# A change to a kernel

A Trainium2 kernel in raw Bass. Each change is traced through the code before it is run; then its result is given, and at the end why.

## The inputs

The reference program's inputs, by name, type and shape:

~~~text
x: float32 [8, 1024, 64]
adj: float32 [8, 1024, 1024]
nodemask: bool [8, 1024]
L0_gnn_W1: float32 [64, 128]
L0_gnn_b1: float32 [128]
L0_gnn_W2: float32 [128, 64]
L0_gnn_b2: float32 [64]
~~~

## The kernel

This version passes the check below. Parts that the changes do not touch are left out, as marked.

~~~python
import concourse.bass as bass
from concourse import mybir
from contextlib import ExitStack
FP32 = mybir.dt.float32
FP16 = mybir.dt.float16
BF16 = mybir.dt.bfloat16
I32 = mybir.dt.int32
ALU = mybir.AluOpType
ACT = mybir.ActivationFunctionType
AX = mybir.AxisListType
NETWORKS = {
    3: [(0, 2), (0, 1), (1, 2)],
    4: [(0, 2), (1, 3), (0, 1), (2, 3), (1, 2)],
    5: [(0, 3), (1, 4), (0, 2), (1, 3), (0, 1), (2, 4), (1, 2), (3, 4), (2, 3)],
# ... lines 15 to 20 stand in the diff
         (3, 12), (13, 14), (4, 8), (7, 11), (1, 2), (1, 4), (7, 13), (2, 8), (11, 14), (2, 4), (5, 6),
         (9, 10), (11, 13), (3, 8), (7, 12), (6, 8), (10, 12), (3, 5), (7, 9), (3, 4), (5, 6), (7, 8),
# ... lines 23 to 26 left out
def network_steps(slots, spares):
    wanted = set(range(top_rank(slots) + 1))
    kept = []
    wires = min(n for n in NETWORKS if n >= slots)
# ... lines 31 to 35 left out
    at = list(range(slots))
    free = list(range(slots, slots + spares))
# ... lines 38 to 55 left out
def quantile_gnn(nc, x, adj, nodemask, W1, b1, W2, b2, out):
    B, N, C = x.shape
    H = W1.shape[1]
    P = 128
    T = N // P
    NT = B * T
    BIG = 1e30
    LIST, SHORT = 16, 8
    FOLD = 4
# ... lines 65 to 67 left out
    PAIRS = T // 2
# ... lines 69 to 71 left out
    TOPS = 16
    RANKS = 12
    CH = 1
    NRING = 4
    NSIGN = 12
    NY = 2
    NB = 4
    UP = 4096.0
# ... lines 80 to 86 stand in the diff
             ("list", 6), ("list", 7), ("sort", 2), ("sort", 3)]
    group_of = {b: (g, i) for g, bs in enumerate(GROUPS) for i, b in enumerate(bs)}
# ... lines 89 to 96 stand in the diff
        at = HALF * (g % 2)
        for k in range(NK):
            slots, spares, n = class_shape(g, k)
            size = (slots + 1 + spares) * n * C
            need = max([i + 1 for i, (a, z) in enumerate(taken_parts) if a < at + size and at < z], default=0)
# ... lines 102 to 109 stand in the diff
        col, fill = 0, 0
        for k in range(NK):
# ... lines 112 to 114 left out
            fill, col = fill + n, col + n
            assert fill <= T
            if k in CUTS[g]:
                n_chunk, fill = n_chunk + 1, 0
# ... lines 119 to 125 stand in the diff
        if kind == "list":
# ... lines 127 to 129 left out
    uses.append(("finish", GROUPS[-1][0]))
    use_of = {u: i for i, u in enumerate(uses)}
# ... lines 132 to 138 stand in the diff
    ctx = ExitStack()
    with ctx:
        def sb(name, shape, dt):
            return ctx.enter_context(nc.sbuf_tensor(name, shape, dt))
        def sem(name):
            return ctx.enter_context(nc.semaphore(name))
# ... lines 145 to 148 left out
        arena = sb("arena", [P, ARENA], FP32)
        top_hot = sb("top_hot", [P, FOLD, T, P], FP16)
        recm = sb("recm", [P, 2, T, RW], FP16)
        h_low = sb("h_low", [P, 2, T, 2, C], BF16)
        res = sb("res", [P, T, C], FP32)
# ... lines 154 to 160 stand in the diff
        h1_sb = sb("h1_sb", [H, 2, HALF_N], FP32)
        yb = sb("yb", [P, NY, T, C], FP32)
        xr = sb("xr", [P, NY, T, C], FP32)
        acc = sb("acc", [P, NT], FP32)
        accc = sb("accc", [P, T], FP32)
        dcol = sb("dcol", [P, T, DEG], FP16)
# ... lines 167 to 172 stand in the diff
        ent_bit = sb("ent_bit", [P, FOLD, T, SHORT], I32)
        cand = sb("cand", [P, T, FOLD, SHORT], FP32)
# ... lines 175 to 180 left out
        top_list = sb("top_list", [P, 4, LIST], FP32)
        top_tmp = sb("top_tmp", [P, LIST], FP32)
# ... lines 183 to 189 stand in the diff
        ksum = sb("ksum", [P, T], FP32)
        keep = sb("keep", [P, T, 3, SHORT], FP32)
        kept = sb("kept", [P, T, SHORT], FP32)
        lists = sb("lists", [P, T, LIST], FP32)
# ... lines 194 to 196 left out
        flags = sb("flags", [P, B, 4, T], FP32)
# ... lines 198 to 201 left out
        scale = sb("scale", [P, NT], FP32)
        shift = sb("shift", [P, NT], FP32)
        ident = sb("ident", [P, P], FP32)
# ... lines 205 to 207 left out
        ones_h = sb("ones_h", [P, P], FP16)
# ... lines 209 to 222 stand in the diff
        b2s = sb("b2s", [1, HT * C], FP32)
# ... lines 224 to 226 left out
        padrow = sb("padrow", [1, C], FP32)
        root = sb("root", [P, 1], FP32)
        ps = ctx.enter_context(nc.psum_tensor("ps", [P, 8, 512], FP32))
        fold_ps = ps[:, 0:2, :].rearrange("p a (s n) -> p a s n", n=NF)
        moved_ps = ps[:, 2:4, 0:4 * RW].rearrange("p a (r w) -> p a r w", w=RW)
        pos_ps = ps[:, 2, 4 * RW:4 * RW + T * DEG].rearrange("p (t k) -> p t k", t=T)
        all_ps = ps[:, (PAIRS + 1) % 2, 0:3 * TOPS].rearrange("p (a k) -> p a k", a=3)
# ... lines 234 to 244 left out
        g_at = 3 * T * N // 2
        g_ones = arena[:, g_at:g_at + N // 2].bitcast(BF16)
        g_flip = arena[:, g_at + N // 2:g_at + N].bitcast(BF16)
# ... lines 248 to 256 stand in the diff
        oT_ps = h1_ps[0:C, :]
        y_ps = ps[:, 6, :].rearrange("p (t c) -> p t c", t=T)
        def wires(g, k):
            slots, spares, n = class_shape(g, k)
            a = places[g, k][0]
            return arena[:, a:a + (slots + 1 + spares) * n * C].rearrange(
                "p (s t c) -> p s t c", s=slots + 1 + spares, t=n)
# ... lines 264 to 267 left out
        pad_out = [sem(f"pad_out{b}") for b in range(B)]
        pool_step = sem("pool_step")
        consts_made = sem("consts_made")
# ... lines 271 to 275 left out
        folded = sem("folded")
# ... lines 277 to 286 left out
        spread_ready = sem("spread_ready")
        idx_ready = sem("idx_ready")
# ... lines 289 to 291 left out
        weights_ready = sem("weights_ready")
# ... lines 293 to 300 left out
        table_stored = [sem(f"table_stored{b}") for b in range(B)]
        rows_stored = sem("rows_stored")
        gathered = {(g, k): sem(f"gathered{g}_{k}") for g in range(len(GROUPS)) for k in range(NK)}
        sorted_ready = sem("sorted_ready")
        weighed = sem("weighed")
        summed = sem("summed")
        part_out = sem("part_out")
        part_less = sem("part_less")
        turned = sem("turned")
        late_hot_ready = sem("late_hot_ready")
        turned_out = sem("turned_out")
        hidden = sem("hidden")
# ... lines 313 to 346 left out
        g_fin_ready = sem("g_fin_ready")
# ... lines 348 to 354 stand in the diff
            return top_rank(CLASSES[k][2] + 1) + 1
# ... lines 356 to 359 left out
        def half_no(b, half):
            return 2 * finish_order.index(b) + half
# ... lines 362 to 370 stand in the diff
            if use == 0:
                return
            kind, b = uses[use - 1]
# ... lines 374 to 386 left out
        def _(sp):
            sp.dma_start(xh[:, 0:T, :], x_t[:, 0:T, :]).then_inc(x_in, 16)
            def load_adj(c):
                if c >= NRING:
                    sp.wait_ge(signed, (c - NRING + 1) * CH)
# ... lines 392 to 395 left out
            sp.dma_start(mask8[:, :], nodemask.rearrange("b (t p) -> (b t) p", p=P)).then_inc(small_in, 16)
            sp.dma_start(w1s[0:C, :], W1).then_inc(small_in, 16)
            sp.dma_start(w1s[C:2 * C, :], W1).then_inc(small_in, 16)
            sp.dma_start(b1s[:, :], b1.rearrange("(h a) -> h a", a=1)).then_inc(small_in, 16)
            sp.dma_start(w2s[:, :], W2).then_inc(small_in, 16)
            for i in range(HT):
                sp.dma_start(b2s[:, i * C:(i + 1) * C], b2.rearrange("(a c) -> a c", a=1)).then_inc(small_in, 16)
            sp.wait_ge(pads_made, 1)
            def reload_x(b):
                n = finish_order.index(b)
                if n >= NY:
                    sp.wait_ge(fin_ready, n - NY + 1)
                sp.dma_start(xr[:, n % NY, :, :], x_t[:, b * T:(b + 1) * T, :]).then_inc(xr_in[n % NY], 16)
            def store(b):
                n = finish_order.index(b)
                sp.wait_ge(fin_ready, n + 1)
                sp.dma_start(out_t[:, b * T:(b + 1) * T, :], yb[:, n % NY, :, :]).then_inc(out_done[n % NY], 16)
            def store_half(b, half):
                n = finish_order.index(b)
                cut = slice(half * HT, (half + 1) * HT)
                sp.wait_ge(fin_ready, half_no(b, half) - halves_before_group(LATE) + finish_order.index(GROUPS[LATE][0]) + 1)
                sp.dma_start(out_t[:, b * T + half * HT:b * T + (half + 1) * HT, :],
                             yb[:, n % NY, cut, :]).then_inc(out_done[n % NY], 16)
            for c in range(NRING, NT // CH):
                if c == T // CH + NRING:
                    sp.wait_ge(x_in, 16)
                    sp.dma_start(xh[:, T:NT, :], x_t[:, T:NT, :]).then_inc(x_in, 16)
                if c == (NT - T // 2) // CH:
                    for b in GROUPS[0]:
                        reload_x(b)
                    for b in GROUPS[0]:
                        store(b)
# ... lines 428 to 434 stand in the diff
                for b in bs:
# ... lines 436 to 441 left out
            with sp.If(general_taken(sp) > 0):
                sp.wait_ge(all_stored, 1)
                with sp.Fori(0, B) as b:
                    sp.dma_start(g_h, h_rows_t[:, bass.ds(b * T, T), :]).then_inc(g_h_in, 16)
                    sp.dma_start(g_x, x_t[:, bass.ds(b * T, T), :]).then_inc(g_h_in, 16)
                    for i in range(T):
                        sp.wait_ge(g_adj_used, b * T + i + 1)
                        sp.dma_start(g_adj, adj_t[:, bass.ds(b * T + i, 1), :].rearrange(
                            "p t n -> p (t n)")).then_inc(g_adj_in, 16)
                    sp.wait_ge(g_hT_out, b + 1)
                    sp.dma_start(h_turned[bass.ds(b, 1), :, :].rearrange("b c n -> c (b n)"),
                                 g_oT).then_inc(g_hT_stored, 16)
                    sp.wait_ge(g_hT_stored, 16 * (b + 1))
                    sp.sem_inc(g_passed, 1)
                    with sp.Fori(0, C) as c:
                        sp.wait_ge(g_chan_done, b * C + c + 1)
                        sp.dma_start(g_row, h_turned[bass.ds(b, 1), bass.ds(c, 1), :].rearrange(
                            "b c n -> (b c) n").partition_broadcast(P)).then_inc(g_row_in, 16)
                    sp.wait_ge(g_fin_ready, b + 1)
                    sp.dma_start(out_t[:, bass.ds(b * T, T), :], g_fin).then_inc(g_out_done, 16)
                    sp.wait_ge(g_out_done, 16 * (b + 1))
                    sp.sem_inc(g_passed, 1)
        @block.gpsimd
        def _(pool):
            pool.memset(eyes[:, :, :], 0.0).then_inc(pool_step, 1)
            pool.memset(key_rows[:, :, :], 0.0).then_inc(pool_step, 1)
# ... lines 468 to 483 stand in the diff
            pool.affine_select(out=tri[:, :], in_=tri[:, :], compare_op=ALU.is_ge, fill=0.0, base=0,
                               pattern=[[-1, P]], channel_multiplier=1).then_inc(consts_made, 1)
# ... lines 486 to 492 left out
            pool.affine_select(out=ident[:, :], in_=ident[:, :], compare_op=ALU.not_equal, fill=1.0, base=0,
# ... lines 494 to 501 stand in the diff
                pool.memset(taushare[:, q:q + 1], tau * share)
# ... lines 503 to 536 stand in the diff
            tally = {}
            def note(ins, s=None):
                s = dve_step if s is None else s
                tally[id(s)] = tally.get(id(s), 0) + 1
                ins.then_inc(s, 1)
                return s, tally[id(s)]
            def step(ins, s=None):
                dve.wait_ge(*note(ins, s))
            def over(ap, shape):
                return ap.unsqueeze(2).to_broadcast(shape)
# ... lines 547 to 575 left out
            def top_entries(b, i):
                u = unit_no(b, i)
                dve.wait_ge(folded, u + 1)
# ... lines 579 to 604 left out
            def list_rows(b, hot_made):
                s = b % 2
                cut = slice(b * T, (b + 1) * T)
                dve.wait_ge(*hot_made)
# ... lines 609 to 614 stand in the diff
                    hot = make_hot(use, t, posd[:, t:t + 1])
                dve.wait_ge(*hot)
# ... lines 617 to 639 left out
            def list_top(b):
                u = unit_no(b, PAIRS)
                fold = fold_ps[:, u % 2, 0, :]
                dve.wait_ge(folded, u + 1)
# ... lines 644 to 660 left out
                skip, two = place[:, 1:2], place[:, 2:3]
                step(nc.vector.tensor_scalar(skip, m, 11.0, 6.0, ALU.is_ge, ALU.mult))
# ... lines 663 to 681 stand in the diff
                removed = all_ps[:, 1:3, :].rearrange("p a k -> p (a k)").unsqueeze(1).to_broadcast(full)
                step(nc.vector.tensor_tensor(hit[:, :, :], over(own, full), removed, ALU.is_equal))
# ... lines 684 to 697 left out
                note(nc.vector.tensor_reduce(kept[:, :, :], keep[:, :, :, :].rearrange("p t a e -> p t e a"),
                                             axis=AX.X, op=ALU.min))
# ... lines 700 to 705 left out
                step(nc.vector.tensor_tensor(lists[:, 1:T, 0:SHORT], kept[:, 1:T, :], srec[:, b, 1:T, 0:SHORT],
                                             ALU.mult))
                if b >= NB:
# ... lines 709 to 715 stand in the diff
                step(nc.vector.tensor_reduce(count[:, :], present[:, :, :], axis=AX.X, op=ALU.add))
                step(nc.vector.tensor_tensor(pos3[:, :, :], over(count[:, :], [P, T, 3]),
                                             taushare[:, :].unsqueeze(1).to_broadcast([P, T, 3]), ALU.mult))
                shape = [P, T, 3, RANKS]
                note(nc.vector.tensor_tensor(dist[:, :, :, :], kshare[:, :, :].unsqueeze(1).to_broadcast(shape),
                                             pos3[:, :, :].unsqueeze(3).to_broadcast(shape), ALU.subtract), dist_ready)
            def weights(b):
# ... lines 723 to 731 stand in the diff
                dve.wait_ge(self_in, GROUPS[g][-1] + 1)
                layers, _ = network_steps(slots + 1, spares)
                last = None
# ... lines 735 to 742 stand in the diff
                    for sa, sb_, mn, mx in layer:
                        if mn is not None:
                            mins.append(note(nc.vector.tensor_tensor(G[:, mn, :, :], G[:, sa, :, :], G[:, sb_, :, :],
                                                                     ALU.min)))
                            last = mins[-1]
                        else:
                            mins.append(None)
                    for j, (sa, sb_, mn, mx) in enumerate(layer):
                        if mx is not None:
                            if mins[j]:
                                dve.wait_ge(*mins[j])
                            last = note(nc.vector.tensor_tensor(G[:, mx, :, :], G[:, sa, :, :], G[:, sb_, :, :],
                                                                ALU.max), sorted_ready if (depth, j) == ends else None)
                assert (depth, j) == ends or not any(mx is not None for *_, mx in layers[-1])
            def back_order(b):
                use = use_of["finish", b]
                hot_user_done(dve, use)
                for t in range(T):
                    make_hot(use, t, srec[:, b, t, R_OWN:R_OWN + 1])
            def late_order(b):
                dve.wait_ge(folded, unit_no(B - 1, PAIRS + 1) + 1)
# ... lines 764 to 781 left out
            def finish(b):
                at = finish_order.index(b) % NY
                dve.wait_ge(y_out, half_no(b, 1) + 1)
                dve.wait_ge(xr_in[at], 16 * (finish_order.index(b) // NY + 1))
                note(nc.vector.tensor_tensor(yb[:, at, :, :], yb[:, at, :, :], xr[:, at, :, :], ALU.add), fin_ready)
# ... lines 787 to 888 left out
            note(nc.vector.memset(root[:, :], 1.0), below_made)
# ... lines 890 to 896 stand in the diff
            scale_and_shift(0)
            dve.wait_ge(consts_made, CONSTS)
            unweighted, coded = [], {}
            for n, (kind, i) in enumerate(STEPS):
# ... lines 901 to 915 left out
                back = GROUPS[i - 1] if i >= 1 else []
                if i == LATE:
                    dve.wait_ge(flag_sum, 1)
                    note(nc.vector.tensor_scalar(taken[:, :], flag_ps, 0.0, None, ALU.is_gt), flag_ready)
# ... lines 920 to 938 stand in the diff
                    finish_half(b, half)
# ... lines 940 to 942 left out
        def _(act):
            def sign(t):
                c = t // CH
                act.wait_ge(adj_in[c % NRING], 16 * (c // NRING + 1))
                if t >= NSIGN:
                    act.wait_ge(folded, unit_no((t - NSIGN) // T, PAIRS) + 1)
# ... lines 949 to 958 left out
            def normalise(b):
                cut = slice(b * T, (b + 1) * T)
                act.wait_ge(shift_ready, b + 1)
                for i in range(T):
                    t = b * T + i
# ... lines 964 to 970 stand in the diff
                if b >= 2:
                    act.wait_ge(rec_moved, b - 1)
                act.activation(recm[:, b % 2, :, R_H:RW], xh[:, b * T:(b + 1) * T, :], ACT.Copy,
                               scale=UP).then_inc(high_ready, 1)
            def mid_part(b):
# ... lines 976 to 978 left out
                act.activation(h_low[:, b % 2, :, 0, :], res[:, :, :], ACT.Copy).then_inc(mid_ready, 1)
            def sorted_records(b):
                act.wait_ge(rec_moved, b + 1)
                act.activation(srec[:, b, :, :].rearrange("p (a r) w -> p a r w", a=2),
                               moved_ps[:, :, :, 0:R_H], ACT.Copy).then_inc(srec_in, 1)
# ... lines 984 to 1001 stand in the diff
                    last = act.activation(tent[:, :, q, :], dist[:, :, q, :], ACT.Relu, bias=share3[:, q:q + 1],
                                          scale=-1.0)
                last.then_inc(tents_ready, 1)
            def weigh(g, k):
                r0, nt, slots, spares = CLASSES[k]
# ... lines 1007 to 1016 stand in the diff
                    last.then_inc(weighed, 1)
            def split_sums(g, k):
                c, fill, _, ends = chunks[g, k]
# ... lines 1020 to 1026 left out
                bank = ps[:, 4 + c % 2, 0:(z - a) * C].rearrange("p (t c) -> p t c", c=C)
                act.wait_ge(summed, class_no(g, k) + 1)
                for part in range(3):
                    if part:
                        act.wait_ge(part_less, 2 * c + part)
                    act.activation(parts[:, a:z, part * C:(part + 1) * C], bank,
                                   ACT.Copy).then_inc(part_out, 1)
            def turned_half(j, bank):
                act.wait_ge(turned, j + 1)
                if j >= 2:
                    act.wait_ge(hidden, j - 1)
                act.activation(o_sb[:, j % 2, :], bank, ACT.Copy).then_inc(turned_out, 1)
# ... lines 1039 to 1112 left out
        def _(pe):
# ... lines 1114 to 1172 left out
            def tell_all(b):
# ... lines 1174 to 1180 stand in the diff
                n = class_shape(g, k)[2]
                bank = ps[:, 4 + c % 2, 0:(fill + n) * C].rearrange("p (t c) -> p t c", c=C)
                _, where = network_steps(slots + 1, spares)
                G = wires(g, k)
                if first and c >= 2:
                    pe.wait_ge(part_out, 3 * (c - 1))
# ... lines 1187 to 1191 left out
                if ends:
                    z = columns[g, k] + n
                    for part in range(2):
                        pe.wait_ge(part_out, 3 * c + part + 1)
                        nc.tensor.matmul(bank, minus[:, :], parts[:, z - fill - n:z, part * C:(part + 1) * C],
# ... lines 1197 to 1211 stand in the diff
            def hide(j):
# ... lines 1213 to 1222 left out
            def whole_batch(b):
                g, i = group_of[b]
                tiles = [at for k in range(NK) for at in tiles_of(g, k, i)]
                js = [half_no(b, 0), half_no(b, 1)]
                pe.wait_ge(hot_ready, T * (use_of["finish", b] + 1))
                pe.wait_ge(part_out, 3 * chunks_through[g])
                for half, j in enumerate(js):
                    if j >= 2:
                        pe.wait_ge(y_out, j - 1)
                    turn(ps[:, 6 + j % 2, :], onehot, b, half, tiles, True, True)
# ... lines 1233 to 1235 left out
                    to_y(j, ps[:, 6 + j % 2, :])
            def turn_late(k, half_list):
                c = chunks[LATE, k][0]
                pe.wait_ge(part_out, 3 * (c + 1))
                pe.wait_ge(flag_ready, 1)
                ks = [j for j in range(NK) if chunks[LATE, j][0] == c]
                for b, half in half_list:
                    i = group_of[b][1]
                    if i == 0:
                        hot = onehot
                        pe.wait_ge(hot_ready, T * (use_of["finish", b] + 1))
                    else:
                        hot = signs
# ... lines 1249 to 1264 left out
            pe.wait_ge(consts_made, FOLD_CONSTS)
            ahead = {}
            for n, (kind, i) in enumerate(STEPS):
                if kind == "list":
# ... lines 1269 to 1271 left out
                    if i == 0:
                        pe.wait_ge(consts_made, CONSTS)
# ... lines 1274 to 1380 left out
~~~

## The check

Each version is built for the chip and then run in the instruction-level simulator with its race detector on. The run must end, and the outputs must be finite and agree with the reference within bounds. A version can fail by a data race, a semaphore race, a deadlock, NaN or inf, wrong values, a read of memory that it has not written, or a refusal by the build. The simulator fills memory that was never written with NaN and refuses most reads of bytes that still belong to an earlier tile.

## Change 1, to the kernel above

~~~diff
--- before.py
+++ after.py
@@ -15,6 +15,8 @@
     6: [(0, 5), (1, 3), (2, 4), (1, 2), (3, 4), (0, 3), (2, 5), (0, 1), (2, 3), (4, 5), (1, 2), (3, 4)],
     8: [(0, 2), (1, 3), (4, 6), (5, 7), (0, 4), (1, 5), (2, 6), (3, 7), (0, 1), (2, 3), (4, 5), (6, 7),
         (2, 4), (3, 5), (1, 4), (3, 6), (1, 2), (3, 4), (5, 6)],
+    9: [(0, 3), (1, 7), (2, 5), (4, 8), (0, 7), (2, 4), (3, 8), (5, 6), (0, 2), (1, 3), (4, 5), (7, 8), (1, 4), (3, 6),
+        (5, 7), (0, 1), (2, 4), (3, 5), (6, 8), (2, 3), (4, 5), (6, 7), (1, 2), (3, 4), (5, 6)],
     16: [(0, 1), (2, 3), (4, 5), (6, 7), (8, 9), (10, 11), (12, 13), (14, 15), (0, 2), (1, 3), (4, 6), (5, 7),
          (8, 10), (9, 11), (12, 14), (13, 15), (0, 4), (1, 5), (2, 6), (3, 7), (8, 12), (9, 13), (10, 14),
          (11, 15), (0, 8), (1, 9), (2, 10), (3, 11), (4, 12), (5, 13), (6, 14), (7, 15), (5, 10), (6, 9),
@@ -80,7 +82,8 @@
     TAUS = [(0.25, 0.25), (0.5, 0.5), (0.75, 0.25)]
     R_OWN, R_DEG, R_MASK, R_H = SHORT, SHORT + 1, SHORT + 2, SHORT + 3
     RW = R_H + C
-    CLASSES = [(0, 1, 14, 3), (1, 1, 7, 2), (2, 2, 5, 2), (5, 2, 3, 2), (4, 1, 4, 2), (7, 1, 2, 1)]
+    CLASSES = [(0, 1, 14, 3), (0, 1, 8, 3), (1, 1, 7, 2), (2, 2, 5, 2), (5, 2, 3, 2), (4, 1, 4, 2), (7, 1, 2, 1)]
+    LOW, HIGH = 0, 1
     NK = len(CLASSES)
     GROUPS = [[0, 1], [2, 3], [4, 5], [6, 7]]
     STEPS = [("list", 0), ("list", 1), ("list", 2), ("list", 3), ("sort", 0), ("list", 4), ("list", 5), ("sort", 1),
@@ -89,8 +92,19 @@
     finish_order = [b for bs in GROUPS for b in bs]
     def class_shape(g, k):
         r0, nt, slots, spares = CLASSES[k]
-        return slots, spares, nt * len(GROUPS[g])
-    HALF = max(sum((slots + 1 + spares) * nt for _, nt, slots, spares in CLASSES) * len(bs) for bs in GROUPS) * C
+        return slots, spares, 1 if k in (LOW, HIGH) else nt * len(GROUPS[g])
+    def rows_of(i, k):
+        a = 64 * ((i + k) % 2)
+        return slice(a, a + 64)
+    def pieces(k, i):
+        r0, nt, _, _ = CLASSES[k]
+        if k in (LOW, HIGH):
+            return [(0, 0, rows_of(i, k))]
+        return [(r0 + t, t * 2 + i, slice(0, P)) for t in range(nt)]
+    def top_rows(b):
+        a = 64 * group_of[b][1]
+        return slice(a, a + TOPS)
+    HALF = sum((slots + 1 + spares) * n for slots, spares, n in (class_shape(0, k) for k in range(NK))) * C
     ARENA = 2 * HALF
     places, taken_parts = {}, []
     for g in range(len(GROUPS)):
@@ -102,8 +116,8 @@
             places[g, k] = (at, need)
             taken_parts.append((at, at + size))
             at += size
-    CUTS = {g: (2, 5) for g in range(len(GROUPS))}
-    CUTS[len(GROUPS) - 1] = (1, 2, 3, 4, 5)
+    CUTS = {g: (3, 6) for g in range(len(GROUPS))}
+    CUTS[len(GROUPS) - 1] = (2, 3, 4, 5, 6)
     chunks, columns = {}, {}
     n_chunk = 0
     for g in range(len(GROUPS)):
@@ -119,7 +133,7 @@
         assert fill == 0
     chunks_through = {g: max(chunks[g, k][0] for k in range(NK)) + 1 for g in range(len(GROUPS))}
     LATE = len(GROUPS) - 1
-    CODED = 3
+    CODED = 4
     GC = T * max(len(bs) for bs in GROUPS)
     uses = []
     for kind, i in STEPS:
@@ -132,7 +146,12 @@
     x_t = x.rearrange("b (t p) c -> p (b t) c", p=P)
     out_t = out.rearrange("b (t p) c -> p (b t) c", p=P)
     adj_t = adj.rearrange("b (t p) j -> p (b t) j", p=P)
-    tables = [nc.dram_tensor(f"table{b}", [N + 1, C], FP32, kind="Internal").ap() for b in range(B)]
+    tables = [nc.dram_tensor(f"table{g}", [2 * (N + 1), C], FP32, kind="Internal").ap() for g in range(len(GROUPS))]
+    def table_row(b, row):
+        return group_of[b][1] * (N + 1) + row
+    def table_of(b, row, n):
+        a = table_row(b, row)
+        return tables[group_of[b][0]][a:a + n, :]
     h_rows = nc.dram_tensor("h_rows", [B * N, C], FP32, kind="Internal").ap()
     h_rows_t = h_rows.rearrange("(t p) c -> p t c", p=P)
     h_turned = nc.dram_tensor("h_turned", [B, C, N], FP32, kind="Internal").ap()
@@ -154,7 +173,9 @@
         parts = sb("parts", [P, GC, 3 * C], BF16)
         srec = sb("srec", [P, B, T, R_H], FP32)
         nidx = sb("nidx", [P, NB, T, LIST], I32)
+        ntop = sb("ntop", [P, 2, 2, LIST], I32)
         wgt = sb("wgt", [P, NB, T, RANKS], FP32)
+        wtop = sb("wtop", [P, 2, 2, RANKS], FP32)
         dist = sb("dist", [P, T, 3, RANKS], FP32)
         tent = sb("tent", [P, T, 3, RANKS], FP32)
         o_sb = sb("o_sb", [P, 2, HALF_N], FP32)
@@ -167,6 +188,7 @@
         less = sb("less", [P, T, DEG], FP16)
         ptmp = sb("ptmp", [P, T, DEG], FP32)
         posd = sb("posd", [P, T], FP32)
+        swap = sb("swap", [P, 2, T], FP32)
         ent = sb("ent", [P, T, SHORT], FP32)
         ent_int = sb("ent_int", [P, T, SHORT], I32)
         ent_key = sb("ent_key", [P, T, SHORT], I32)
@@ -183,7 +205,7 @@
         gone = sb("gone", [P, 2, LIST], FP32)
         place = sb("place", [P, 4], FP32)
         remv = sb("remv", [P, 3], FP32)
-        spread = sb("spread", [TOPS, 3, TOPS], FP32)
+        spread = sb("spread", [P, 3, TOPS], FP32)
         hit = sb("hit", [P, T, 2 * TOPS], FP32)
         kill = sb("kill", [P, T, 3], FP32)
         kmax = sb("kmax", [P, T], FP32)
@@ -209,14 +231,14 @@
         key_rows = sb("key_rows", [2, 2, NF], FP16)
         descend = sb("descend", [P, N], FP16)
         codes = sb("codes", [P, DEG], FP32)
-        caps = sb("caps", [P, T], FP32)
+        caps = sb("caps", [P, 2, T], FP32)
         kk = sb("kk", [P, LIST], FP32)
         kshare = sb("kshare", [P, 3, RANKS], FP32)
         taushare = sb("taushare", [P, 3], FP32)
         share3 = sb("share3", [P, 3], FP32)
-        beyond = sb("beyond", [P, 1], FP32)
+        beyond = sb("beyond", [P, 2], FP32)
         below = sb("below", [P, 1], FP32)
-        ones_f = sb("ones_f", [TOPS, P], FP32)
+        ones_f = sb("ones_f", [P, P], FP32)
         w1s = sb("w1s", [2 * C, H], FP32)
         b1s = sb("b1s", [H, 1], FP32)
         w2s = sb("w2s", [H, C], FP32)
@@ -248,9 +270,10 @@
         g_ident = arena[:, g_at + N:g_at + N + P // 2].bitcast(BF16)
         g_off = arena[:, g_at + N + P // 2:g_at + N + P].bitcast(BF16)
         g_small = arena[:, g_at + N + P:g_at + N + P + 512]
-        g_rest = arena[:, g_at + N + P + 512:g_at + N + P + 512 + 5 * T * C].rearrange(
-            "p (a t c) -> p a t c", a=5, t=T)
-        g_h, g_agg, g_fin, g_fin2, g_x = [g_rest[:, i, :, :] for i in range(5)]
+        g_rest = arena[:, g_at + N + P + 512:g_at + N + P + 512 + 4 * T * C].rearrange(
+            "p (a t c) -> p a t c", a=4, t=T)
+        g_h, g_agg, g_fin, g_fin2 = [g_rest[:, i, :, :] for i in range(4)]
+        g_x = xr[:, 0, :, :]
         flip_ps = ps[:, 0, :].bitcast(BF16)
         count_ps = [ps[:, 2 * i:2 * i + 2, :].rearrange("p a n -> p (a n)") for i in range(2)]
         h1_ps = ps[:, 4:6, :].rearrange("p a n -> p (a n)")
@@ -348,7 +371,7 @@
         g_out_done = sem("g_out_done")
         g_passed = sem("g_passed")
         SMALL = 16 * (5 + HT)
-        FOLD_CONSTS, CONSTS = FOLD + 1, FOLD + 6
+        FOLD_CONSTS, CONSTS = FOLD + 1, FOLD + 5
         def class_no(g, k):
             return g * NK + k
         def ranks_of(k):
@@ -362,9 +385,7 @@
         def halves_before_group(g):
             return 2 * sum(len(GROUPS[j]) for j in range(g))
         def tiles_of(g, k, i):
-            r0, nt, _, _ = CLASSES[k]
-            nb = len(GROUPS[g])
-            return [(r0 + t, columns[g, k] + t * nb + i) for t in range(nt)]
+            return [(r, columns[g, k] + col, rows) for r, col, rows in pieces(k, i)]
         def stores_before(n):
             return 16 * (n // NY)
         def hot_user_done(eng, use):
@@ -428,7 +449,7 @@
                 load_adj(c)
                 if c >= T // CH and c % 2 == 0 and c // 2 - T // 2 < B:
                     b = c // 2 - T // 2
-                    sp.dma_start(tables[b][N:N + 1, :], padrow[:, :]).then_inc(pad_out[b], 16)
+                    sp.dma_start(table_of(b, N, 1), padrow[:, :]).then_inc(pad_out[b], 16)
             for bs in GROUPS[1:-1]:
                 for b in bs:
                     reload_x(b)
@@ -468,16 +489,15 @@
             pool.memset(tri[:, :], 1.0).then_inc(pool_step, 1)
             pool.memset(ident[:, :], 0.0).then_inc(pool_step, 1)
             pool.memset(minus[:, :], 0.0).then_inc(pool_step, 1)
-            pool.memset(beyond[:, :], 1.0).then_inc(pool_step, 1)
             pool.memset(ones_h[:, :], 1.0)
-            pool.wait_ge(pool_step, 6)
+            pool.wait_ge(pool_step, 5)
             for q in range(FOLD):
                 pool.affine_select(out=eyes[:, q, :], in_=eyes[:, q, :], compare_op=ALU.not_equal,
                                    fill=float(512 << q), base=0, pattern=[[-1, P]],
                                    channel_multiplier=1).then_inc(consts_made, 1)
             pool.iota(key_rows[0:1, :, :], [[0, 2], [-1, NF]], base=NF, channel_multiplier=0,
                       allow_small_or_imprecise_dtypes=True).then_inc(pool_step, 1)
-            pool.wait_ge(pool_step, 7)
+            pool.wait_ge(pool_step, 6)
             pool.affine_select(out=key_rows[:, :, :], in_=key_rows[:, :, :], compare_op=ALU.is_equal,
                                fill=float(512 * ((1 << FOLD) - 1)), base=0, pattern=[[0, 2], [0, NF]],
                                channel_multiplier=1).then_inc(consts_made, 1)
@@ -494,8 +514,6 @@
                                pattern=[[-1, P]], channel_multiplier=1).then_inc(consts_made, 1)
             pool.affine_select(out=minus[:, :], in_=minus[:, :], compare_op=ALU.not_equal, fill=-1.0, base=0,
                                pattern=[[-1, P]], channel_multiplier=1).then_inc(consts_made, 1)
-            pool.affine_select(out=beyond[:, :], in_=beyond[:, :], compare_op=ALU.is_ge, fill=0.0, base=-TOPS,
-                               pattern=[[0, 1]], channel_multiplier=1).then_inc(consts_made, 1)
             pool.iota(kk[:, :], [[1, LIST]], base=1, channel_multiplier=0,
                       allow_small_or_imprecise_dtypes=True)
             for q, (tau, share) in enumerate(TAUS):
@@ -503,34 +521,40 @@
                 pool.memset(share3[:, q:q + 1], share)
                 pool.iota(kshare[:, q, :], [[1, RANKS]], base=0, channel_multiplier=0,
                           allow_small_or_imprecise_dtypes=True).then_inc(pool_step, 1)
-            pool.wait_ge(pool_step, 10)
+            pool.wait_ge(pool_step, 9)
             for q, (tau, share) in enumerate(TAUS):
                 pool.tensor_scalar(kshare[:, q, :], kshare[:, q, :], share, None, ALU.mult)
-            for r0, nt, slots, _ in CLASSES:
-                cap = LIST if r0 == 0 else slots
-                pool.memset(caps[:, r0:r0 + nt], float(2 * cap - N))
             pool.memset(ones_f[:, :], 1.0).then_inc(consts_made, 1)
             def gather(g, k, i):
                 r0, nt, slots, _ = CLASSES[k]
-                b = GROUPS[g][i]
-                for r in range(nt):
+                for t in range(1 if i is None else nt):
                     for s in range(slots):
+                        if i is None:
+                            to, idx = wires(g, k)[:, s, 0, :], ntop[:, g % 2, k, s:s + 1]
+                        else:
+                            to, idx = wires(g, k)[:, s, 2 * t + i, :], nidx[:, GROUPS[g][i] % NB, r0 + t, s:s + 1]
                         pool.indirect_dma_start(
-                            out=wires(g, k)[:, s, r * len(GROUPS[g]) + i, :], out_offset=None,
-                            in_=tables[b][:, :],
-                            in_offset=bass.IndirectOffsetOnAxis(ap=nidx[:, b % NB, r0 + r, s:s + 1], axis=0),
-                            bounds_check=N, oob_is_err=False).then_inc(gathered[g, k], 16)
+                            out=to, out_offset=None, in_=tables[g][:, :],
+                            in_offset=bass.IndirectOffsetOnAxis(ap=idx, axis=0),
+                            bounds_check=2 * N + 1, oob_is_err=False).then_inc(gathered[g, k], 16)
             for g, bs in enumerate(GROUPS):
-                turns = [(k, i) for i in range(len(bs)) for k in range(NK)]
+                whole = [k for k in range(NK) if k not in (LOW, HIGH)]
+                turns = [(LOW, None), (HIGH, None)]
                 if g:
-                    turns.sort()
-                for n, (k, i) in enumerate(turns):
-                    if i == 0 and places[g, k][1]:
+                    turns += [(k, i) for k in whole for i in range(2)]
+                else:
+                    turns = [(k, 0) for k in whole] + turns + [(k, 1) for k in whole]
+                free, there = set(), set()
+                for k, i in turns:
+                    if places[g, k][1] and k not in free:
                         pool.wait_ge(summed, places[g, k][1])
-                    if n == [j for _, j in turns].index(i):
-                        pool.wait_ge(idx_ready, bs[i] + 1)
-                        pool.wait_ge(table_stored[bs[i]], 16)
-                        pool.wait_ge(pad_out[bs[i]], 16)
+                    free.add(k)
+                    for b in bs if i is None else [bs[i]]:
+                        if b not in there:
+                            pool.wait_ge(idx_ready, 3 * (b + 1))
+                            pool.wait_ge(table_stored[b], 16)
+                            pool.wait_ge(pad_out[b], 16)
+                        there.add(b)
                     gather(g, k, i)
         @block.vector
         def _(dve):
@@ -609,6 +633,12 @@
                 dve.wait_ge(counted, b + 1)
                 step(nc.vector.tensor_tensor(ptmp[:, :, :], dcol[:, :, :], pos_ps, ALU.mult))
                 step(nc.vector.tensor_reduce(posd[:, :], ptmp[:, :, :], axis=AX.X, op=ALU.add))
+                if group_of[b][1]:
+                    note(nc.vector.tensor_scalar(swap[:, 0, :], posd[:, :], float(N - P + 1), 64.0, ALU.is_ge, ALU.mult))
+                    step(nc.vector.tensor_scalar(swap[:, 1, :], posd[:, :], float(N - P // 2 + 1), 128.0,
+                                                 ALU.is_ge, ALU.mult))
+                    step(nc.vector.tensor_tensor(swap[:, 0, :], swap[:, 0, :], swap[:, 1, :], ALU.subtract))
+                    step(nc.vector.tensor_tensor(posd[:, :], posd[:, :], swap[:, 0, :], ALU.add))
                 use = use_of["list", b]
                 hot_user_done(dve, use)
                 for t in range(T):
@@ -663,19 +693,21 @@
                 step(nc.vector.scalar_tensor_tensor(skip, m, 13.0, skip, ALU.is_ge, ALU.add))
                 step(nc.vector.scalar_tensor_tensor(skip, m, 15.0, skip, ALU.is_ge, ALU.add))
                 step(nc.vector.tensor_tensor(skip, skip, srec[:, b, 0, R_MASK:R_MASK + 1], ALU.mult))
-                note(nc.vector.tensor_tensor(flags[:, b, 3, 1:2], skip, beyond[:, :], ALU.mult))
+                note(nc.vector.tensor_tensor(flags[:, b, 3, 1:2], skip, beyond[:, group_of[b][1]:group_of[b][1] + 1], ALU.mult))
                 step(nc.vector.tensor_scalar(two, skip, 2.0, None, ALU.mult))
                 note(nc.vector.scalar_tensor_tensor(gone[:, 0, :], kk[:, :], skip, L0, ALU.is_equal, ALU.mult))
                 note(nc.vector.tensor_scalar(remv[:, 0:1], own, 2048.0, None, ALU.add))
                 step(nc.vector.scalar_tensor_tensor(gone[:, 1, :], kk[:, :], two, L0, ALU.is_equal, ALU.mult))
                 step(nc.vector.tensor_reduce(remv[:, 1:3], gone[:, :, :], axis=AX.X, op=ALU.add))
-                note(nc.vector.tensor_tensor(spread[:, :, :], ident[0:TOPS, 0:TOPS].unsqueeze(1).to_broadcast(
-                    [TOPS, 3, TOPS]), over(remv[0:TOPS, :], [TOPS, 3, TOPS]), ALU.mult), spread_ready)
+                tops = top_rows(b)
+                note(nc.vector.tensor_tensor(spread[tops, :, :], ident[tops, tops].unsqueeze(1).to_broadcast(
+                    [TOPS, 3, TOPS]), over(remv[tops, :], [TOPS, 3, TOPS]), ALU.mult), spread_ready)
                 step(nc.vector.tensor_tensor(top_list[:, 1, :], L0, gone[:, 0, :], ALU.subtract))
                 step(nc.vector.tensor_tensor(top_list[:, 2, :], top_list[:, 1, :], gone[:, 1, :], ALU.subtract))
             def list_sorted(b):
                 own = srec[:, b, :, R_OWN]
-                note(nc.vector.tensor_tensor(flags[:, b, 0, :], srec[:, b, :, R_DEG], caps[:, :], ALU.subtract))
+                note(nc.vector.tensor_tensor(flags[:, b, 0, :], srec[:, b, :, R_DEG], caps[:, group_of[b][1], :],
+                                             ALU.subtract))
                 note(nc.vector.tensor_copy(kill[:, :, 0], own))
                 dve.wait_ge(folded, unit_no(b, PAIRS + 1) + 1)
                 full = [P, T, 2 * TOPS]
@@ -709,7 +741,13 @@
                     old_g, _ = group_of[b - NB]
                     for k in range(NK):
                         dve.wait_ge(gathered[old_g, k], 16 * CLASSES[k][2] * class_shape(old_g, k)[2])
-                note(nc.vector.tensor_scalar(nidx[:, b % NB, :, :], lists[:, :, :], -1.0, float(N), ALU.mult, ALU.add),
+                g, i = group_of[b]
+                fill = float(table_row(b, N))
+                for k in (LOW, HIGH):
+                    rows = rows_of(i, k)
+                    note(nc.vector.tensor_scalar(ntop[rows, g % 2, k, :], lists[rows, 0, :], -1.0, fill,
+                                                 ALU.mult, ALU.add), idx_ready)
+                note(nc.vector.tensor_scalar(nidx[:, b % NB, :, :], lists[:, :, :], -1.0, fill, ALU.mult, ALU.add),
                      idx_ready)
                 note(nc.vector.tensor_copy(flags[:, b, 3, 0:1], lists[:, 0, CLASSES[0][2]:CLASSES[0][2] + 1]))
                 step(nc.vector.tensor_scalar(present[:, :, :], lists[:, :, :], 0.0, None, ALU.is_gt))
@@ -723,9 +761,14 @@
                 dve.wait_ge(tents_ready, b + 1)
                 if b >= NB:
                     dve.wait_ge(weighed, ranks_before(group_of[b - NB][0] + 1, 0))
+                g, i = group_of[b]
+                for k in (LOW, HIGH):
+                    rows = rows_of(i, k)
+                    note(nc.vector.tensor_reduce(wtop[rows, g % 2, k, :], tent[rows, 0, :, :].rearrange("p q k -> p k q"),
+                                                 axis=AX.X, op=ALU.add), weights_ready)
                 note(nc.vector.tensor_reduce(wgt[:, b % NB, :, :], tent[:, :, :, :].rearrange("p t q k -> p t k q"),
                                              axis=AX.X, op=ALU.add), weights_ready)
-            def sort_class(g, k, between=None, at=None):
+            def sort_class(g, k):
                 slots, spares, n = class_shape(g, k)
                 G = wires(g, k)
                 dve.wait_ge(gathered[g, k], 16 * slots * n)
@@ -735,8 +778,6 @@
                 ends = [(i, j) for i, layer in enumerate(layers) for j, (_, _, _, mx) in enumerate(layer)
                         if mx is not None][-1]
                 for depth, layer in enumerate(layers):
-                    if depth == at:
-                        between()
                     if last:
                         dve.wait_ge(*last)
                     mins = []
@@ -890,7 +931,16 @@
             note(nc.vector.memset(padrow[:, :], BIG), pads_made)
             note(nc.vector.memset(lists[:, :, :], 0.0))
             note(nc.vector.memset(below[:, :], -1.17549435e-38), below_made)
+            note(nc.vector.memset(beyond[:, :], 1.0))
+            for k, (r0, nt, slots, _) in enumerate(CLASSES):
+                cap = LIST if k == LOW else slots
+                for i in range(2):
+                    rows = rows_of(i, k) if k in (LOW, HIGH) else slice(0, P)
+                    note(nc.vector.memset(caps[rows, i, r0:r0 + nt], float(2 * cap - N)))
             step(nc.vector.memset(flags[:, :, :, :], 0.0))
+            for i in range(2):
+                rows = top_rows(GROUPS[0][i])
+                step(nc.vector.memset(beyond[rows, i:i + 1], 0.0))
             statistics(0)
             dve.wait_ge(small_in, SMALL)
             note(nc.vector.tensor_copy(maskr[:, :], mask8[:, :]), mask_float)
@@ -920,19 +970,17 @@
                 for k in range(NK):
                     if k == CODED and n + 1 < len(STEPS) and STEPS[n + 1][0] == "list":
                         coded[STEPS[n + 1][1]] = code_degrees(STEPS[n + 1][1])
-                    if k == 0 and back:
-                        back_order(back[0])
-                        sort_class(i, k, lambda: back_order(back[1]), 9)
-                    else:
-                        sort_class(i, k)
+                    if k < len(back):
+                        back_order(back[k])
+                    sort_class(i, k)
                     for b in unweighted:
                         weights(b)
                     unweighted = []
-                    if k < len(back):
-                        finish(back[k])
-                    if i == LATE and k == 0:
+                    if 1 <= k <= len(back):
+                        finish(back[k - 1])
+                    if i == LATE and k == 1:
                         late_order(GROUPS[LATE][1])
-                    if i == LATE and k == 1:
+                    if i == LATE and k == 2:
                         back_order(GROUPS[LATE][0])
             for b in GROUPS[LATE]:
                 for half in range(2):
@@ -964,7 +1012,7 @@
                     act.activation(xh[:, t, :], xh[:, t, :], ACT.Relu, bias=shift[:, t:t + 1],
                                    scale=scale[:, t:t + 1]).then_inc(h_ready, 1)
                 act.wait_ge(h_ready, (b + 1) * T)
-                act.dma_start(tables[b][0:N, :].rearrange("(t p) c -> p t c", p=P),
+                act.dma_start(table_of(b, 0, N).rearrange("(t p) c -> p t c", p=P),
                               xh[:, cut, :]).then_inc(table_stored[b], 16)
                 act.dma_start(h_rows_t[:, cut, :], xh[:, cut, :]).then_inc(rows_stored, 16)
             def high_part(b):
@@ -984,18 +1032,22 @@
             def own_values(b):
                 act.wait_ge(self_moved, b + 1)
                 g, i = group_of[b]
-                nb = len(GROUPS[g])
                 for k, (r0, nt, slots, _) in enumerate(CLASSES):
                     if places[g, k][1]:
                         act.wait_ge(summed, places[g, k][1])
-                    to = wires(g, k)[:, slots, :, :].rearrange("p (r b) c -> p r b c", b=nb)
+                    if k in (LOW, HIGH):
+                        rows = rows_of(i, k)
+                        last = act.activation(wires(g, k)[rows, slots, 0, :], moved_ps[rows, 0, 0, R_H:RW], ACT.Copy,
+                                              scale=1.0 / UP)
+                        continue
+                    to = wires(g, k)[:, slots, :, :].rearrange("p (r b) c -> p r b c", b=2)
                     last = act.activation(to[:, :, i, :], moved_ps[:, r0 // 4, r0 % 4:r0 % 4 + nt, R_H:RW], ACT.Copy,
                                           scale=1.0 / UP)
                 last.then_inc(self_in, 1)
             def tents(b):
                 act.wait_ge(dist_ready, b + 1)
                 if b >= 1:
-                    act.wait_ge(weights_ready, b)
+                    act.wait_ge(weights_ready, 3 * b)
                 act.activation(dist[:, :, :, :], dist[:, :, :, :], ACT.Abs).then_inc(tent_step, 1)
                 act.wait_ge(tent_step, b + 1)
                 for q in range(3):
@@ -1007,10 +1059,13 @@
                 bs = GROUPS[g]
                 _, where = network_steps(slots + 1, spares)
                 G = wires(g, k)
-                act.wait_ge(weights_ready, bs[-1] + 1)
+                act.wait_ge(weights_ready, 3 * (bs[-1] + 1))
                 act.wait_ge(sorted_ready, class_no(g, k) + 1)
                 for r in range(ranks_of(k)):
-                    for t in range(nt):
+                    if k in (LOW, HIGH):
+                        col = G[:, where[r], 0, :]
+                        last = act.activation(col, col, ACT.Copy, scale=wtop[:, g % 2, k, r:r + 1])
+                    for t in range(0 if k in (LOW, HIGH) else nt):
                         for i, b in enumerate(bs):
                             col = G[:, where[r], t * len(bs) + i, :]
                             last = act.activation(col, col, ACT.Copy, scale=wgt[:, b % NB, r0 + t, r:r + 1])
@@ -1174,7 +1229,7 @@
                 pe.wait_ge(consts_made, CONSTS)
                 pe.wait_ge(spread_ready, b + 1)
                 pe.wait_ge(fold_free, unit_no(b, PAIRS + 1) - 1)
-                nc.tensor.matmul(all_ps, ones_f[:, :], spread[:, :, :], start=True, stop=True).then_inc(folded, 1)
+                nc.tensor.matmul(all_ps, ones_f[top_rows(b), :], spread[top_rows(b), :, :], start=True, stop=True).then_inc(folded, 1)
             def sum_class(g, k):
                 r0, nt, slots, spares = CLASSES[k]
                 c, fill, first, ends = chunks[g, k]
@@ -1197,15 +1252,15 @@
                                          start=False, stop=part == 1, skip_group_check=True).then_inc(part_less, 1)
             def turn(bank, hot, b, half, tiles, first, ends):
                 cols = slice(half * HALF_N, (half + 1) * HALF_N)
-                for n, (r, col) in enumerate(tiles):
-                    nc.tensor.matmul(bank, parts[:, col, 0:2 * C], hot[:, r, cols],
+                for n, (r, col, rows) in enumerate(tiles):
+                    nc.tensor.matmul(bank, parts[rows, col, 0:2 * C], hot[rows, r, cols],
                                      start=first and n == 0, stop=False, skip_group_check=True)
                 if first:
                     for i in range(HT):
                         nc.tensor.matmul(bank[0:C, i * P:(i + 1) * P], xh[:, b * T + half * HT + i, :], ident[:, :],
                                          start=False, stop=False, skip_group_check=True)
-                for n, (r, col) in enumerate(tiles):
-                    last = nc.tensor.matmul(bank[0:C, :], parts[:, col, 2 * C:3 * C], hot[:, r, cols],
+                for n, (r, col, rows) in enumerate(tiles):
+                    last = nc.tensor.matmul(bank[0:C, :], parts[rows, col, 2 * C:3 * C], hot[rows, r, cols],
                                             start=False, stop=ends and n == len(tiles) - 1, skip_group_check=True)
                 if ends:
                     last.then_inc(turned, 1)
~~~

### Trace

1. Hunks in order.
- A 9-wire network is added.
- CLASSES goes from 6 to 7 entries. Tile 0 splits into LOW (14 slots) and HIGH (8 slots), one column each per group.
- `rows_of`, `pieces`, `top_rows`, HALF, CUTS and CODED change.
- DRAM tables are per group, `[2*(N+1), C]`.
- New tiles are `ntop`, `wtop` and `swap`. `caps`, `beyond`, `spread` and `ones_f` are reshaped.
- `g_x` moves from the arena to `xr[:, 0]`.
- CONSTS drops to FOLD+5, and `pool_step` waits drop to 5, 6 and 9.
- Gathers are reordered, and `idx_ready` and `weights_ready` become 3 per batch.
- `list_rows` swaps `posd`. `back_order` and `finish` move between classes.
- `own_values`, `tell_all` and `turn` use partition slices.

2. Geometry. The views give T = 8, C = 64, N = 1024. Columns per group are 1, 1, 2, 4, 4, 2, 2, which is 16 = GC. CUTS (3, 6) give fills 1+1+2+4 = 8 and 4+2+2 = 8. The last group fills 4, 4, 4, 2, 2. `assert fill <= T` and `assert fill == 0` hold, and chunk numbering matches `class_shape`.

3. Arena. The wires are 18 + 12 + 20 + 32 + 24 + 14 + 8 = 128, so HALF = 8192 and ARENA = 16384 floats. `g_at` = 12288, plus 1024 + 128 + 512 + 2048, ends at 16000. Five arrays would end at 16512, which explains why `g_x` left. `xr[:, 0]` has shape [P, T, C], and its load sits behind `sp.wait_ge(all_stored, 1)`. Ordinary finishes read `xr` before their stores. A later trip loads after `g_out_done`. The arena shrinks by 3072 bytes and the new tiles are smaller, so space closes.

4. Network of 9. The seven layers hold 4+4+4+3+4+3+3 = 25 comparators and match the known 25-comparator sorter. The last layer is (1,2), (3,4), (5,6), whose outputs are low ranks wanted for a 0.75 quantile of 9. With 3 spares a layer of 4 must be split. The 8-wire class already has layers of 4 with 2 spares, so the scheduling splits layers by free slots. Its lines are left out. The final `assert` looks satisfied, since (5,6) keeps its max.

5. Constants. `pool_step` counts eyes, key_rows, tri, ident and minus = 5, the iota = 6, and three kshare = 9. `consts_made` counts 4 eyes, key_rows, tri, ident, minus and ones_f = 9 = FOLD + 5. `beyond` and `caps` now come from Vector notes. `step(nc.vector.memset(flags...))` waits for all of them before `beyond[rows, i:i+1]` is zeroed, so that overwrite is ordered. `caps` rows for i=0 are LOW 0:64 and HIGH 64:128, and for i=1 they are reversed. All 128 rows are written.

6. Swap. With `descend` running down from N, position j corresponds to posd = N − j, if the name and the constants are read so. Positions 0..63 have posd ≥ N−63 and get +64 −128 = −64, moving to 64..127. Positions 64..127 get +64, moving to 0..63. The first write is a note, and the following `step` waits on a later count of the same semaphore, so both halves are complete before the subtract. `R_OWN` travels with the record, so `back_order` stays right under any row permutation.

7. Top rows. For i=1 the sixteen highest degrees lie in rows 64:80. `ident[64:80, 64:80]` is a diagonal block, and `remv[64:80]` and `spread[64:80]` start in the same quadrant. The matmul takes `ones_f` and `spread` at 64 with K=16, and 64 is a legal row start. `beyond[:, 1]` is zero exactly there.

8. Indices. `fill` is 1024 for i=0 and 2049 for i=1, which are the pad rows, and `bounds_check=2 * N + 1` admits 2049. `ntop` LOW receives 0:64 from i=0 and 64:128 from i=1, and HIGH the reverse, so every partition is written before a gather that waits for both batches. Gather increments are LOW 14, HIGH 8, and whole classes slots*nt*2. These equal `16 * slots * n` over 16.

9. Reuse. `ntop[g % 2]` of group 0 is rewritten by b=4 only after `gathered[old_g, k]` is full for every k. `wtop` waits for `weighed` through the old group. `tents` waits `3 * b` for all three reductions of the previous batch, and `weigh` waits `3 * (bs[-1] + 1)`. Pool waits `3 * (b + 1)`. The increments come from one strict FIFO engine, so these counts have one meaning.

10. Does group 0 read a table still being written? Its first turns are `(k, 0)` for whole classes. Besides `idx_ready`, they wait only for `table_stored[0]` and `pad_out[0]`, while `in_=tables[g][:, :]` spans both batches. ACT's store to rows 1025..2048 may be in flight. The actual indices of batch 0 are at most 1024, since `fill` is 1024 and list values are non-negative, so the bytes moved are disjoint. By bytes this closes. A detector that charges a gather with its entire source pattern would report a race here, and the Trainium skill does not say how it counts. This remains the largest doubt.

11. Partition-sliced turning. For i=0, LOW uses rows 0:64 and HIGH rows 64:128 of distinct columns, matching `hot[rows, r, cols]`. K=64 starts at 0 or 64, which is legal. The first matmul has start=True over the full M=128, so the bank is cleared once. The Trainium skill's PSUM page warns that two row tiles writing one bank at once collide on silicon. These two matmuls go back to back into one bank, a real chip hazard. They are also one engine's stream, and matmuls start and complete in program order, so values in an ordered simulation are right. Whether the simulator models row-tile overlap is not shown.

12. Own values. LOW and HIGH each receive 64 rows per batch. `self_in` for both batches is awaited before sorting, so both halves are present.

13. Deadlock over `back_order`. Vector now runs back_order(back[0]), sort 0, weights, back_order(back[1]), sort 1, finish(back[0]), sort 2, finish(back[1]). back_order(back[1]) needs the tensor engine done with back[0], whose one-hot is already out. Nothing printed makes that wait on class 1 of the current group. In the last group the order of LATE[0] moves to k=2, where its first chunk now ends. The scalar and tensor main loops are left out. A cycle would need `tents` behind the turning of back[1], and no printed line shows it.

14. Weighing. Counts, rows, indices, reuse and space close. The riskiest new access is the group 0 gather over a half-stored shared table. It is closed by the batch 0 `fill` together with the `table_stored` and `pad_out` waits, unless the detector widens it. Row tiles sharing a bank come second, and an unseen order on ACT third. The forecast is a pass, with a data race as the chief alternative.

Verdict before the run: it passes the check (chance of passing: 66 in 100).

### Result

The version failed with a data race.

~~~text
PsumBankConflict: PSUM bank conflict (core 0): PE WRITE(ps) and the earlier PE WRITE(ps) both use PSUM bank 6, partitions 0-31, and nothing orders them: the earlier instruction is PE instruction #1620 and engine PE is only synchronized with PE instructions through #1619. PSUM collision: two Tensor Engine matmuls from different row tiles (stationary operands at SBUF partitions 0 and 64, tiling mode 64x128) write the same PSUM bank quadrant (partitions 0-127 and 0-127) without ordering. The PE array runs different row tiles of one tiling mode concurrently; on trn2 this is NRT error 1004 (PSUM_COLLISION) at 4 or more fp32 columns per matmul and silently wrong sums at 1-2 columns.
Prior Instruction I-8701 :  PE Matmult wait:S[part_out]>=6 out=[dt.float32@ps_set+3072:[[4096, 128], [1, 512]]] in=[dt.float16@onehot_set:[[8192, 64], [1, 512]], dt.bfloat16@parts_set:[[3072, 64], [1, 128]]] start_tensor_calc=True stop_tensor_calc=False tile_size=(64, 128) tile_position=(0, 0) 
Current Instruction I-8702 :  PE Matmult out=[dt.float32@ps_set+3072:[[4096, 128], [1, 512]]] in=[dt.float16@onehot_set+524288:[[8192, 64], [1, 512]], dt.bfloat16@parts_set+196800:[[3072, 64], [1, 128]]] start_tensor_calc=False stop_tensor_calc=False tile_size=(64, 128) tile_position=(64, 0) 
~~~

## Trying a fix

Step 11 found this: in `turn`, LOW's matmul (I-8701, `tile_position=(0, 0)`) and HIGH's (I-8702, `tile_position=(64, 0)`) both write bank 6, #1620 unordered. A semaphore must chain them, in the second loop too. Full-height matmuls would mix both batches' rows.

~~~diff
--- before.py
+++ after.py
@@ -331,4 +331,5 @@
         part_less = sem("part_less")
         turned = sem("turned")
+        row_turn = sem("row_turn")
         late_hot_ready = sem("late_hot_ready")
         turned_out = sem("turned_out")
@@ -1251,9 +1252,19 @@
                         nc.tensor.matmul(bank, minus[:, :], parts[:, z - fill - n:z, part * C:(part + 1) * C],
                                          start=False, stop=part == 1, skip_group_check=True).then_inc(part_less, 1)
+            row_turns = []
+            def turn_piece(to, left, right, rows, start, stop):
+                narrow = rows.stop - rows.start < P
+                if narrow and row_turns:
+                    pe.wait_ge(row_turn, len(row_turns))
+                ins = nc.tensor.matmul(to, left, right, start=start, stop=stop, skip_group_check=True)
+                if narrow:
+                    ins.then_inc(row_turn, 1)
+                    row_turns.append(1)
+                return ins
             def turn(bank, hot, b, half, tiles, first, ends):
                 cols = slice(half * HALF_N, (half + 1) * HALF_N)
                 for n, (r, col, rows) in enumerate(tiles):
-                    nc.tensor.matmul(bank, parts[rows, col, 0:2 * C], hot[rows, r, cols],
-                                     start=first and n == 0, stop=False, skip_group_check=True)
+                    turn_piece(bank, parts[rows, col, 0:2 * C], hot[rows, r, cols], rows,
+                               first and n == 0, False)
                 if first:
                     for i in range(HT):
@@ -1261,6 +1272,6 @@
                                          start=False, stop=False, skip_group_check=True)
                 for n, (r, col, rows) in enumerate(tiles):
-                    last = nc.tensor.matmul(bank[0:C, :], parts[rows, col, 2 * C:3 * C], hot[rows, r, cols],
-                                            start=False, stop=ends and n == len(tiles) - 1, skip_group_check=True)
+                    last = turn_piece(bank[0:C, :], parts[rows, col, 2 * C:3 * C], hot[rows, r, cols], rows,
+                                      False, ends and n == len(tiles) - 1)
                 if ends:
                     last.then_inc(turned, 1)
~~~

Every 64-row matmul in `turn` now waits for the completion of all earlier ones there, so LOW and HIGH are ordered in both loops and between calls. The count rises by one per narrow matmul on one engine. The last tile of an ending turn is full height, so it keeps only `turned`. One semaphore is added. The remaining risk is a later fault in left-out loops, or a detector that also wants an order between 64-row and full-height matmuls. Chance of passing: 77 in 100.

The patched version passed the check.

The run confirms that chaining the 64-row matmuls through `row_turn` clears the conflict and that the check finds no second fault behind it; the patched version was not run on a chip. The patch cures the fault and keeps the split. It gives up any overlap of narrow matmuls, also between halves in banks 6 and 7, where this fault needs no order. The semaphore is one way and not, as "must" has it, the only one: accumulating each row tile in a PSUM bank of its own would also keep the two writes apart, with the sums added afterwards.

## Why change 1 failed

The deciding rule stands in both the message and the Trainium skill's PSUM page: different row tiles of one tiling mode must not write one bank quadrant together. The page measured error 1004 at 4 or more fp32 columns. The first loop's matmuls write 512 columns each, so on a chip that error would be expected. Before the change `turn` read all 128 rows of `parts` and `hot`, which left no two row tiles to collide.

The trace in hindsight. Step 11 reached the exact pair and cited the PSUM warning. It then let the hazard go with "They are also one engine's stream, and matmuls start and complete in program order, so values in an ordered simulation are right".

Program order was taken to answer bank sharing. The same page denies that: software must synchronise different row tiles that write one bank. The check counts a PSUM bank conflict as a data race, so correct values could not close it. `rows_of` with `start=first and n == 0` into one `bank` showed the fault before the run. Step 14 then ranked it below the gather.

Step 10's doubt was unfounded for this check: the patched version still names all of `tables[g]` in batch 0's gathers and passed. The indices are disjoint by the arithmetic of `fill`. Step 13's unseen order did not deadlock either.

To carry over. When a change slices a matmul's contraction rows into parts that start at different partitions, check whether any two of the slices write the same PSUM bank quadrant with no wait on completion to order them. TensorE program order does not make different row tiles of one tiling mode safe there.
